# A change to a kernel

A Trainium2 kernel in raw Bass. Each change is traced through the code before it is run; then its result is given, and at the end why.

## The inputs

The reference program's inputs, by name, type and shape:

~~~text
x: float32 [6250, 128]
src: int32 [200000]
dst: int32 [200000]
edge_attr_2: float32 [200000, 2]
L0_gnn_W1: float32 [258, 128]
L0_gnn_b1: float32 [128]
L0_gnn_gamma: float32 [128]
L0_gnn_beta: float32 [128]
L0_gnn_W2: float32 [128, 128]
L0_gnn_b2: float32 [128]
L1_gnn_W0: float32 [128, 128]
L1_gnn_b0: float32 [128]
L1_gnn_W1: float32 [128, 128]
L1_gnn_b1: float32 [128]
L1_gnn_W2: float32 [128, 128]
L1_gnn_b2: float32 [128]
~~~

## The kernel

This version passes the check below. Parts that the changes do not touch are left out, as marked.

~~~python
import concourse.bass as bass
from concourse import mybir
from contextlib import ExitStack
F32 = mybir.dt.float32
I32 = mybir.dt.int32
BF16 = mybir.dt.bfloat16
U16 = mybir.dt.uint16
ALU = mybir.AluOpType
ACT = mybir.ActivationFunctionType
AX = mybir.AxisListType.X
NODES, EDGES, D, P = 6250, 200000, 128, 128
B = -(-NODES // P)
ROWS = B * P
BN_EPS = LN_EPS = 1e-5
SKIP = 1 << 20
NODE_TILES = B
EPT = 125
EDGE_TILES = EDGES // EPT
COLS = 1597
# ... lines 20 to 26 stand in the diff
HP = (14, 11)
RING = 2 * B * P + 4 * sum(HP) * P
FIRST, LOOPED = 6, 42
BASE = 400
AR, GR = 18, 13
QUARTERS = ((0, 3), (3, 6), (6, 9), (9, 13))
QCELLS = (12, 12, 12, 13)
STRIP = 512
def general_path(nc, sem, t, out):
    x, src, dst, attr = t["x"], t["src"], t["dst"], t["attr"]
    w1, b1, gamma, beta, w2, b2 = t["w1"], t["b1"], t["gamma"], t["beta"], t["w2"], t["b2"]
    conv_w, conv_b = [t["cw0"], t["cw1"], t["cw2"]], [t["cb0"], t["cb1"], t["cb2"]]
    ident_in, lower_in = t["ident_f"], t["lower"]
    ctx = ExitStack()
    with ctx:
        def sb(name, shape, dt=F32):
            return ctx.enter_context(nc.sbuf_tensor("any_" + name, shape, dt))
        def ps(name, shape):
            return ctx.enter_context(nc.psum_tensor("any_" + name, shape, F32))
        def table(name, width=D):
            return nc.dram_tensor("any_" + name, [ROWS, width], F32).ap()
        p_table, q_table = table("p_table"), table("q_table")
        msg_sum, src_count, degree = table("msg_sum"), table("src_count"), table("degree")
        inv_root = table("inv_root")
        x1_table = table("x1_table")
        g_table = [table(f"g_table{c}") for c in range(3)]
        conv_sum = [table(f"conv_sum{c}") for c in range(3)]
        w1_sb = sb("w1_sb", [P, 2, D])
        wa_sb = sb("wa_sb", [P, 2, D])
        w2_sb = sb("w2_sb", [P, D])
        cw_sb = sb("cw_sb", [P, 3, D])
        vec = sb("vec", [P, 7, D])
        B1, GAMMA, BETA, B2, CB = 0, 1, 2, 3, 4
        ident = sb("ident", [P, P])
        lower = sb("lower", [P, P])
        ones = sb("ones", [P, P])
        zeros = sb("zeros", [P, D])
        key_row_i = sb("key_row_i", [P, EPT], I32)
        key_row = sb("key_row", [P, EPT])
        src_i = sb("src_i", [P, 1], I32)
        dst_i = sb("dst_i", [P, 1], I32)
        at = sb("at", [P, 2])
        key_f = sb("key_f", [P, 1])
        equal = sb("equal", [P, EPT])
        earlier = sb("earlier", [P, EPT])
        n_earlier = sb("n_earlier", [P, 1])
        write_f = sb("write_f", [P, 1])
        write_i = sb("write_i", [P, 1], I32)
        from_src = sb("from_src", [P, D])
        from_dst = sb("from_dst", [P, D])
# ... lines 77 to 115 left out
        small += [(vec[:, n, :], v.to_broadcast([P, D])) for n, v in enumerate([b1, gamma, beta, b2, *conv_b])]
        def setup_sync(eng):
            for to, of in small:
                eng.dma_start(to, of).then_inc(loaded, 16)
            eng.wait_ge(preset, 2)
            for t in (msg_sum, src_count, degree):
                what = ones if t is degree else zeros
# ... lines 123 to 131 left out
        def node_pass(name, loads, transposed, weights, compute, stores, rows_last=P, before=None):
            got, done, stored = (sem(f"{name}_{s}") for s in ("got", "done", "stored"))
            if transposed is not None:
                ready, turned, copied, made = (sem(f"{name}_{s}") for s in ("ready", "turned", "copied", "made"))
            def rows(t, i):
                return t[bass.ts(i, P), :]
            def sync(eng):
                with eng.Fori(0, NODE_TILES) as i:
                    for to, of in loads:
                        eng.dma_start(to, rows(of, i)).then_inc(got, 16)
                    wait_then(eng, done, i + 1)
                    for to, of in stores:
                        eng.dma_start(rows(to, i), of).then_inc(stored, 16)
                    wait_then(eng, stored, 16 * len(stores) * (i + 1))
            def vector(eng, chain):
                base = chain.at
                with eng.Fori(0, NODE_TILES) as i:
# ... lines 149 to 153 left out
                    if transposed is not None:
# ... lines 155 to 163 left out
            def tensor(eng):
                if transposed is None:
                    return
                with eng.Fori(0, NODE_TILES) as i:
# ... lines 168 to 170 left out
                    for w, to in zip(weights, (nps, npq)):
                        last = nc.tensor.matmul(to[:, :], nT[:, :], w, start=True, stop=True)
# ... lines 173 to 182 left out
        def inverse_root(c, name, i, to, of, t):
# ... lines 184 to 186 left out
            c(nc.vector.reciprocal(to, t))
            c(nc.vector.tensor_tensor(t, to, to, ALU.mult))
            c(nc.vector.tensor_tensor(t, t, of, ALU.mult))
            c(nc.vector.tensor_scalar(t, t, -0.5, 1.5, ALU.mult, ALU.add))
            c(nc.vector.tensor_tensor(to, to, t, ALU.mult))
        ROOT_STEPS = 5
        def root_service(name, to, of, times):
            before = roots[name] = roots["all"]
            roots["all"] += times
            def scalar(eng):
                with eng.Fori(0, times) as i:
                    eng.wait_ge(root_asked, i + (before + 1))
                    nc.scalar.activation(to, of, ACT.Sqrt).then_inc(rooted, 1)
# ... lines 200 to 202 left out
        def layer_norm(c, a, b, to, sc, name):
# ... lines 204 to 210 left out
            c(nc.vector.tensor_scalar(to, a, sc[:, 2:3], None, ALU.mult))
        LN_STEPS = 7 + ROOT_STEPS
        def edge_pass(name, key, src_rows=None, dst_rows=None, compute=None, sum_to=None, all_sum=False, after=None):
            got, formed, products, updated = (sem(f"{name}_{s}") for s in ("got", "formed", "products", "updated"))
            scattered = sem(f"{name}_scattered") if sum_to is not None else None
            keys = {"src": src, "dst": dst}.get(key)
            key_i = {"src": src_i, "dst": dst_i}.get(key)
            n_loads = 3 + (keys is not None)
            gathers = [(to, tab, idx) for to, tab, idx in
                       ((from_src, src_rows, src_i), (from_dst, dst_rows, dst_i), (row_sum, sum_to, key_i)) if tab is not None]
            gathered = [sem(f"{name}_gathered{n}") for n in range(len(gathers))]
            row_keys = keys.rearrange("(t e) a -> t (e a)", e=EPT) if keys is not None else None
            def sync(eng):
                with eng.Fori(0, EDGE_TILES) as i:
# ... lines 225 to 227 left out
                    if keys is not None:
                        eng.dma_start(key_row_i[0:EPT, :], row_keys[bass.ds(i, 1), :].to_broadcast([EPT, EPT])).then_inc(got, 16)
                    if sum_to is not None:
# ... lines 231 to 233 left out
            def gpsimd(eng):
                with eng.Fori(0, EDGE_TILES) as i:
                    wait_then(eng, got, 16 * n_loads * (i + 1))
                    for (to, tab, idx), landed in zip(gathers, gathered):
                        nc.gpsimd.indirect_dma_start(to[0:EPT, :], None, tab,
# ... lines 239 to 241 left out
                    if sum_to is not None:
# ... lines 243 to 249 left out
            def vector(eng, chain):
                base, steps = chain.at, (compute.steps if compute else 0) + (8 if sum_to is not None else 0)
                with eng.Fori(0, EDGE_TILES) as i:
                    chain.at = base + i * steps
                    e = slice(0, EPT)
                    eng.wait_ge(got, 16 * n_loads * (i + 1))
                    if sum_to is not None:
# ... lines 257 to 271 left out
                    if sum_to is not None:
# ... lines 273 to 282 left out
            def tensor(eng):
                result = compute.result if compute else (from_src if src_rows is not None else ones)
# ... lines 285 to 299 left out
        e = slice(0, EPT)
# ... lines 301 to 324 left out
        def hidden(c):
            edge_h(c)
        hidden.result = h[0]
        def take_mean(c):
            c(nc.vector.tensor_scalar(mean[:, :], total[:, :], 1.0 / EDGES, None, ALU.mult))
        edge_pass("mean", None, p_table, q_table, hidden, all_sum=True, after=take_mean)
# ... lines 331 to 358 left out
        def first_norm(c):
# ... lines 360 to 365 left out
            layer_norm(c, nb[:, :], na[:, :], n_out[:, :], stat, "first")
        root_service("first", root[:, 0:1], stat[:, 1:2], NODE_TILES)
        fence("x1", [node_pass("first_norm", [(nx[:, :], x), (nin[:, :], msg_sum), (ncnt[:, :], src_count)], nin[:, :],
                               [w2_sb[:, :]], first_norm, [(x1_table, n_out[:, :])])])
        def scaled(rows):
# ... lines 371 to 380 left out
        for layer in range(3):
# ... lines 382 to 388 left out
            fence("sums", [edge_pass(f"sums{layer}", "dst", g_table[layer], sum_to=conv_sum[layer])])
# ... lines 390 to 420 left out
def build(nc, t, out):
# ... lines 422 to 424 left out
    lrow_dram = table("lrow_dram", [B, 2, B, P], BF16); arow_dram = table("arow_dram", [B, AR, 4 * GR, P], BF16)
# ... lines 426 to 428 left out
    with outer:
# ... lines 430 to 433 left out
        sb, _ = mk(outer)
        V = nc.vector
# ... lines 436 to 439 left out
        masks = sb("masks", [P, 10])
# ... lines 441 to 444 left out
        S = {n: sem(n) for n in """src_in attr_in const_in weights_in xT_in dv dve_start pe_start ints_done fields_done attr_hi rec_out proj_ready p_done q_done hi res mid low
# ... lines 446 to 455 left out
        fit_sem = lambda n: fit_stack.enter_context(nc.semaphore(n))
        S.update({n: fit_sem(n) for n in """phase2 rows_set dv2 moments_in squared square_used weighed stats_made bn_sqrt bn_rooted bound_ready credits t_ready hf_ready
             mm_done z_hi z_res z_mid z_low sum_done sum_taken credits3 node_done dinv_made dinv_out dinv_in s_scaled s_turned s_copied s_made x_normed x_turned x_copied x_made
             chunk_used y_taken yt_ready tail_done ln_ask ln_root out_ready out_sent dv3 root_a root_b x_in bias_done g_taken""".split()})
        t_in = [fit_sem(f"t_in{u}") for u in range(4)]
        attr_rows = [fit_sem(f"attr_rows{u}") for u in range(2)]
# ... lines 462 to 470 left out
        def newton(link, to, of, t):
            link(V.reciprocal(to, t))
            link(V.tensor_tensor(t, to, to, ALU.mult))
            link(V.tensor_tensor(t, t, of, ALU.mult))
            link(V.tensor_scalar(t, t, -0.5, 1.5, ALU.mult, ALU.add))
            link(V.tensor_tensor(to, to, t, ALU.mult))
# ... lines 477 to 486 left out
        with early:
# ... lines 488 to 490 left out
            prod_raw = sb("prod_raw", [P, 2 * 4 * TPB * B], BF16)
            pf = prod_raw[:].bitcast(F32)[:, 0:ROWS].rearrange("p (b d) -> p b d", b=B)
            acc = early.enter_context(nc.sbuf_tensor("acc", [P, 2 * D], F32))
            pS = early.enter_context(nc.psum_tensor("pS", [P, 512], F32))
# ... lines 495 to 504 left out
            with one:
# ... lines 506 to 528 left out
                orank = in_q3.take(TG * P * 2).rearrange("p (g l u) -> p g l u", g=TG, u=2)
                hot = in_q3.take(B * HT).rearrange("p (k t) -> p k t", k=B)
                scan = in_q3.take(B * HT).rearrange("p (k t) -> p k t", k=B)
                sel = in_q3.take(B * TPB).rearrange("p (k t) -> p k t", k=B)
                hot_p = in_q3.take(TG * B * 2).rearrange("p (g k u) -> p g k u", g=TG, k=B)
                rec = [in_q3.take(NF * TPB).rearrange("p (f t) -> p f t", f=NF) for u in range(2)]
                prod = prod_raw[:].rearrange("p (f g k u) -> p f g k u", f=8, g=TG, u=2)
                in_x1 = Carve(x1_f[:, X1_FREE:].bitcast(BF16))
                scan_mask = in_x1.take(B * HT).rearrange("p (k t) -> p k t", k=B)
# ... lines 538 to 550 left out
                key = sb("key", [P, TPB], BF16); rank = sb("rank", [P, TPB], BF16)
# ... lines 552 to 559 left out
                loads = [(w1[:], t["w1"][0:2 * D, :].rearrange("(a p) d -> p a d", a=2)), (wrep[:], t["wrep"]), (masks[:], t["masks"]),
                         (wa[:, 0, :], t["w1"][2 * D:2 * D + 1, :].to_broadcast([P, D])), (wa[:, 1, :], t["w1"][2 * D + 1:2 * D + 2, :].to_broadcast([P, D])),
                         (cf[1:3, 0:D], t["w1"][2 * D:2 * D + 2, :])]
                loads += [(vec[:, n, :], t[k].to_broadcast([P, D])) for n, k in enumerate(("b1", "gamma", "beta", "b2", "cb0", "cb1", "cb2"))]
# ... lines 564 to 567 left out
                def group(g):
                    return range(4 * g, min(4 * g + 4, B))
                def sp_1(sp):
                    for to, of in ((src_i, t["src_t"]), (dst_i, t["dst_t"]), (samp_i[:], t["samp"])):
                        sp.dma_start(to, of).then_inc(S["src_in"], 16)
                    sp.dma_start(attr_f, t["attr_t"]).then_inc(S["attr_in"], 16)
                    for to, of in consts:
                        sp.dma_start(to, of).then_inc(S["const_in"], 16)
                    sp.wait_ge(S["dve_start"], CLEARED)
                    for to, of in loads:
                        sp.dma_start(to, of).then_inc(S["weights_in"], 16)
# ... lines 579 to 582 left out
                    def load_rec(c, u):
                        col = offs[0:1, bass.ds(c, 1)] if not isinstance(c, int) else offs[0:1, c:c + 1]
                        at = nc.values_load(col, engines=[mybir.EngineType.SP], min_val=0, max_val=LAST_START, skip_runtime_bounds_check_because="a count of samples, times their distance")
                        sp.dma_start(rec[u], rec_dram[:, bass.ds(at, P * TPB)].rearrange("f (p t) -> p f t", p=P)).then_inc(rec_in[u], 16)
                    load_rec(0, 0)
                    load_rec(1, 1)
                    for g in range(13):
                        w, u, rows = in_group[g], g % 2, slice(g * 512, g * 512 + in_group[g] * P)
                        put(sp, S["p_done"], g + 1)
                        sp.dma_start(pq_dram[0, rows, :].rearrange("(b p) d -> p b d", p=P), pst[u][:, 0:w, :]).then_inc(proj_out[u], 16)
                        put(sp, S["q_done"], g + 1)
                        sp.dma_start(pq_dram[1, rows, :].rearrange("(b p) d -> p b d", p=P), qst[u][:, 0:w, :]).then_inc(proj_out[u], 16)
                        put(sp, S["low"], 2 * g + 2)
                        sp.dma_start(q3_dram[:, 4 * g:4 * g + w, :, :], q3st[u][:, 0:w, :, :]).then_inc(proj_out[u], 16)
                    def step(s, m, par, bkt, h_, a_, y_, st_):
                        if isinstance(s, int) and s == B:
# ... lines 599 to 601 left out
                        if bkt and not (isinstance(s, int) and (s == 0 or s == B - 1)):
                            put(sp, S["prod_ready"], s)
                            load_rec(s + 1, 1 - par)
                        if y_:
                            if not (isinstance(s, int) and s < 5):
                                put(sp, S["gq_ready"], s - 4)
                            rows = slice((s - 3) * P, (s - 2) * P) if isinstance(s, int) else bass.ds((s - 3) * P, P)
                            sp.dma_start(qp[1 - par], pq_dram[:, rows, :].rearrange("a p d -> p a d")).then_inc(qp_in[1 - par], 16)
                        if h_:
                            one = slice(s - 1, s) if isinstance(s, int) else bass.ds(s - 1, 1)
# ... lines 612 to 615 left out
                        if a_:
                            two = slice(s - 2, s - 1) if isinstance(s, int) else bass.ds(s - 2, 1)
# ... lines 618 to 626 left out
                def pool_1(pool):
                    def step(s, m, par, bkt, h_, a_, y_, st_):
                        if a_:
                            diagonal = abuf[par][:, s - 2:s - 1, :] if isinstance(s, int) else abuf[par][:, bass.ds(s - 2, 1), :]
# ... lines 631 to 650 left out
                def pe_1(pe):
# ... lines 652 to 655 left out
                    def project(g, par, need):
# ... lines 657 to 659 left out
                        for w, bank in ((0, pA[par]), (1, pY[par])):
                            for k in range(in_group[g]):
                                last = nc.tensor.matmul(bank[:, k * P:(k + 1) * P], xT[:, (g * 4 + k) * P:(g * 4 + k + 1) * P], w1[:, w, :], start=True, stop=True)
# ... lines 663 to 667 left out
                    def neighbours(s, par, half):
                        c, u = s - 2, par
                        for g in range(*HALVES[half]):
                            n = c * 13 + g
                            bank = pA[(g + u) % 2]
                            if not (isinstance(s, int) and n < 2):
                                pe.wait_ge(S["a_ready"], n - 1)
                            for k, b in enumerate(group(g)):
                                at = b - 4 * HALVES[half][0]
                                last = nc.tensor.matmul(bank[:, k * P:(k + 1) * P], hs[half][:, at // 2, :, at % 2], hd[half][:, at // 2, :, at % 2], start=True, stop=True)
                            last.then_inc(S["pa_ready"], 1)
                            for b in group(g):
# ... lines 680 to 685 left out
                    def y_group(s, par, g):
                        for b in group(g):
# ... lines 688 to 690 left out
                    def both(s, par, half, a_, y_):
                        if a_:
                            pe.wait_ge(S["hsd_ready"], (s - 2) * 2 + (half + 1))
                            if half == 0 and not (isinstance(s, int) and s < 3):
                                pe.wait_ge(S["t_read"], s - 2)
                        groups = neighbours(s, par, half) if a_ else range(*HALVES[half])
                        for g in groups:
                            if y_:
                                if g == 0:
                                    pe.wait_ge(S["a_final"], s - 2)
                                    if not (isinstance(s, int) and s < 5):
                                        pe.wait_ge(S["r_ready"], s - 4)
                                y_group(s, par, g)
                    def step(s, m, par, bkt, h_, a_, y_, st_):
                        if bkt:
                            pe.wait_ge(S["hot_ready"], s + 1)
                            if not (isinstance(s, int) and s == 0):
                                pe.wait_ge(S["cells_ready"], s)
                            for i in range(TPB):
                                last = nc.tensor.matmul(pbk[:, BASE:BASE + B], upper[:], hot_p[:, i // 2, :, i % 2], start=i == 0, stop=i == TPB - 1)
                            last.then_inc(S["base_ready"], 1)
                        if h_:
                            pe.wait_ge(S["cells_ready"], s)
                            if not (isinstance(s, int) and s < 2):
# ... lines 715 to 721 left out
                        if bkt:
                            pe.wait_ge(S["prod_ready"], s + 1)
                            pe.wait_ge(S["orank_ready"], s + 1)
                            for i in range(TPB):
                                last = nc.tensor.matmul(pbk[:, 0:8 * B], orank[:, i // 2, :, i % 2], prod[:, :, i // 2, :, i % 2], start=i == 0, stop=i == TPB - 1)
# ... lines 727 to 732 left out
                def act_1(act):
# ... lines 734 to 737 left out
                    for n, (f, of) in enumerate(((0, src_b), (2, src_i), (1, dst_b), (3, dst_i))):
                        act.wait_ge(S["ints_done"], n + 1)
                        nc.scalar.activation(recw[:, f, :], of, ACT.Identity, bias=(zero_col if f == 1 else one_col)[:, 0:1]).then_inc(S["fields_done"], 1)
# ... lines 741 to 743 left out
                    for g in range(14):
                        if g < 13:
# ... lines 746 to 751 left out
                            nc.scalar.activation(p3[:, 4 * g:4 * g + w, 0, :], pst[u][:, 0:w, :], ACT.Copy).then_inc(S["hi"], 1)
                            act.wait_ge(S["q_done"], g + 1)
                            nc.scalar.activation(q3st[u][:, 0:w, 0, :], qst[u][:, 0:w, :], ACT.Copy).then_inc(S["hi"], 1)
# ... lines 755 to 760 left out
                    def evacuate(s, m, par):
                        c, u = s - 2, par
                        if not (isinstance(s, int) and s < 4):
                            act.wait_ge(a_out[u], 16 * (m - 1))
                            act.wait_ge(S["y_ready"], s - 3)
                        for g in range(13):
                            w = len(group(g))
                            act.wait_ge(S["pa_ready"], c * 13 + (g + 1))
                            nc.scalar.activation(abuf[u][:, 4 * g:4 * g + w, :], pA[(g + u) % 2][:, 0:w * P].rearrange("p (b d) -> p b d", d=P), ACT.Copy).then_inc(S["a_ready"], 1)
                    def step(s, m, par, bkt, h_, a_, y_, st_):
# ... lines 771 to 773 left out
                        if h_:
                            act.wait_ge(S["turned"], s)
                            if not (isinstance(s, int) and s < 3):
# ... lines 777 to 780 left out
                        if bkt:
                            act.wait_ge(S["prod_used"], s + 1)
                            if not (isinstance(s, int) and s < 2):
# ... lines 784 to 786 left out
                            nc.scalar.activation(lo_all[:, :, s:s + 1] if isinstance(s, int) else lo_all[:, :, bass.ds(s, 1)], got[:, 0:1, :].rearrange("p f b -> p b f"), ACT.Copy)
                            nc.scalar.activation(cells[par][:, 0:8, 0:B], got, ACT.Copy).then_inc(S["cells_ready"], 1)
                    drive(act, step)
                def dve_1(dve):
# ... lines 791 to 795 left out
                    for to, v in ((one_col[:], 1.0), (zero_col[:], 0.0), (ones_f[:], 1.0), (onesb[:], 1.0), (scan_mask, 1.0), (cf[:], 0.0), (zerob[:], 0.0), (acc[:], 0.0)):
                        link(V.memset(to, v))
# ... lines 798 to 842 left out
                    link(V.tensor_scalar(wr[0], wb[0], masks[:, 0:1], None, ALU.mult))
                    link(V.scalar_tensor_tensor(out=wr[1], in0=wb[1], scalar=masks[:, 1:2], in1=wr[0], op0=ALU.mult, op1=ALU.add))
                    link(V.scalar_tensor_tensor(out=wv[:], in0=wb[2], scalar=masks[:, 2:3], in1=wr[1], op0=ALU.mult, op1=ALU.add))
                    for i in range(15):
# ... lines 847 to 858 left out
                        if 0 <= i - 1 < 13:
                            g, w, u = i - 1, in_group[i - 1], (i - 1) % 2
                            dve.wait_ge(S["hi"], 2 * g + 1)
                            V.tensor_tensor(rp[u][:, 0:w, :], pst[u][:, 0:w, :], p3[:, 4 * g:4 * g + w, 0, :], ALU.subtract).then_inc(S["res"], 1)
                            dve.wait_ge(S["hi"], 2 * g + 2)
# ... lines 864 to 866 left out
                    for j, (x_, y_) in enumerate(((0, 0), (0, 1), (1, 1))):
# ... lines 868 to 883 left out
                    def one_hot(to, of, pairs_):
                        dims = [P, pairs_, P, 2]
                        return V.tensor_tensor(to, iota_lo[:].unsqueeze(1).to_broadcast(dims), of.unsqueeze(2).to_broadcast(dims), ALU.is_equal)
                    def slot_hots(s, par, half):
                        c, u = s - 1, 1 - par
                        dve.wait_ge(S["cells_ready"], s)
                        if not (isinstance(s, int) and s < 2):
                            dve.wait_ge(S["hsd_used"], c * 2 + (half - 1))
                        cols = slice(4 * HALVES[half][0], 4 * HALVES[half][0] + 2 * HP[half])
# ... lines 893 to 895 left out
                    def step(s, m, par, bkt, h_, a_, y_, st_):
                        u = par
                        base, done = (n1[0] if isinstance(s, int) else s * LINKS + (loop_base[0] - FIRST * LINKS)), [0]
# ... lines 899 to 906 left out
                        def product(f):
                            dims = [P, TG, B, 2]
                            return V.tensor_tensor(prod[:, f, :, :, :], hot_p, rec[u][:, 2 + f, :].rearrange("p (g u) -> p g u", u=2).unsqueeze(2).to_broadcast(dims), ALU.mult)
                        def stat(k):
# ... lines 911 to 921 left out
                            if k == 3:
                                after(last_r[0])
                                dve.wait_ge(qp_in[u], 16 * (m - 1))
                                if not (isinstance(s, int) and s < 6):
                                    dve.wait_ge(S["gq_ready"], s - 5)
                                here = in_degree[:, s - 4:s - 3] if isinstance(s, int) else in_degree[:, bass.ds(s - 4, 1)]
                                V.tensor_tensor(r_in[u], rc, Y_[:, 2 * D:3 * D], ALU.add)
                                V.tensor_copy(into[u][:], here).then_inc(S["r_ready"], 1)
                        def edge_totals():
                            b = s - 2
                            T_ = pX[:, 0:7]
                            here = in_degree[:, b:b + 1] if isinstance(s, int) else in_degree[:, bass.ds(b, 1)]
# ... lines 934 to 936 left out
                        if bkt:
                            dve.wait_ge(rec_in[u], 16 * (m + 1))
                            block = iota_c[:, s:s + 1] if isinstance(s, int) else iota_c[:, bass.ds(s, 1)]
                            keyed = mark(V.scalar_tensor_tensor(out=key[:], in0=rec[u][:, 1, :], scalar=block, in1=rec[u][:, 0, :], op0=ALU.is_equal, op1=ALU.mult))
                            after(keyed)
                            dims = [P, TG, B, 2]
                            V.tensor_tensor(hot_p, iota_blk[:].unsqueeze(1).to_broadcast(dims), key[:].rearrange("p (g u) -> p g u", u=2).unsqueeze(2).to_broadcast(dims), ALU.is_equal).then_inc(S["hot_ready"], 1)
                            dims = [P, B, TG, 2]
                            hotted = mark(V.tensor_tensor(hot[:, :, 2:].rearrange("p k (g u) -> p k g u", u=2), iota_blk[:].unsqueeze(2).to_broadcast(dims), key[:].rearrange("p (g u) -> p g u", u=2).unsqueeze(1).to_broadcast(dims), ALU.is_equal))
                            dve.wait_ge(S["hot_ready"], s + 1)
                            if not (isinstance(s, int) and s == 0):
# ... lines 948 to 960 left out
                                stat(1)
                            after(selected)
                            first = mark(V.tensor_tensor(sel[:, 0:24, :], sel[:, 0:24, :], sel[:, 25:49, :], ALU.add))
                            if st_:
                                stat(2)
                            after(first)
                            second = mark(V.tensor_tensor(sel[:, 0:12, :], sel[:, 0:12, :], sel[:, 13:25, :], ALU.add))
                            if st_:
                                stat(3)
                            after(second)
                            with nc.allow_low_precision(reason="one term of each sum is not zero, and a rank up to 128 is exact"):
                                ranked = mark(V.tensor_reduce(out=rank[:], in_=sel[:, 0:13, :].rearrange("p k t -> p t k"), op=ALU.add, axis=AX))
                            after(ranked)
                            one_hot(orank, rank[:].rearrange("p (g u) -> p g u", u=2), TG).then_inc(S["orank_ready"], 1)
                        elif st_:
                            for k in range(4):
                                stat(k)
                        if h_:
                            slot_hots(s, par, 0)
                        if a_:
                            edge_totals()
                        if h_:
                            slot_hots(s, par, 1)
                        if isinstance(s, int):
                            n1[0] += done[0]
                            loop_base[0] = n1[0]
                        else:
                            assert done[0] == LINKS
                            n1[0] = loop_base[0] + LINKS * LOOPED
                    loop_base = [0]
                    drive(dve, step)
                    V.tensor_scalar(deg_all[:], in_degree[:], 1.0, None, ALU.add).then_inc(S["t_read"], 1)
                    dve.wait_ge(S["pe_start"], CLOSED)
                    link(V.tensor_reduce(out=placed[:], in_=counts[:, :, 6], op=ALU.add, axis=AX))
                    V.memset(dummy[:], 0.0).then_inc(S["dve_start"], 1)
                    dve.wait_ge(S["pe_start"], ALL_PLACED)
                    V.tensor_scalar(fits[:], pbk[:, 0:1], float(EDGES) - 0.5, None, ALU.is_gt).then_inc(S["fits_ready"], 1)
                    dve.wait_ge(S["fits_ready"], 1)
                phase_one = (sp_1, pool_1, pe_1, act_1, dve_1)
            two = ExitStack()
            with two:
                sb, ps = mk(two)
                T = [prod_raw[:, k * 24 * P:k * 24 * P + 2 * QCELLS[k] * P].rearrange("p (f s) -> p f s", f=2) for k in range(4)]
                ring_h = ring_f[:, B * 130:B * 130 + BW * P // 2].bitcast(BF16)
                PAIRS = (6, 6, 6, 7)
                hotf = [ring_h[:, k * 12 * P:(k * 12 + 2 * PAIRS[k]) * P].rearrange("p (g l u) -> p g l u", l=P, u=2) for k in range(4)]
                res = [ring_f[:, B * 130 + BW * P // 2 + u * 512:B * 130 + BW * P // 2 + min(u * 512 + 512, 2176)].rearrange("p (c d) -> p c d", d=D) for u in range(5)]
                x1_free = x1_f[:, X1_FREE:]
                zb = [x1_free[:, u * 768:min(u * 768 + 768, 3264)].bitcast(BF16).rearrange("p (c m d) -> p c m d", m=3, d=D) for u in range(5)]
# ... lines 1010 to 1016 stand in the diff
                banks = [ph[u][:, :] for u in range(4)] + [pS[:, 0:P]]
                st = ps("st", [P, 512])
                def which(g):
                    return 4 if g == 12 else g % 4
                def users(b, g):
                    return b * 13 + (0 if g == 12 else g - 4 if g < 4 else g - 3)
                def bank_free(eng, s, b, g):
                    if not (isinstance(b, int) and b == 0 and (g < 4 or g == 12)):
                        eng.wait_ge(s, users(b, g))
                def each_block(eng, one_block, unroll):
                    one_block(0, 0, 0)
                    with eng.Fori(0, (B - 1) // unroll) as k:
                        for h in range(unroll):
                            one_block(k * unroll + (1 + h), k * (unroll // 2) + (1 + h) // 2, (1 + h) % 2)
                def sp_2(sp):
                    sp.wait_ge(S["rows_set"], 1)
                    def attributes(b, u):
                        rows = arow_dram[b:b + 1] if isinstance(b, int) else arow_dram[bass.ds(b, 1)]
                        for k in range(4):
                            n = 13 if k == 0 else 12
                            sp.dma_start(at_rows[u][32 * k:32 * k + AR, 0:n, :], rows.rearrange("a f (g k) s -> k (a f) g s", k=4)[k][:, 0:n, :]).then_inc(attr_rows[u], 16)
                    def quarter(b, k):
                        c0 = 4 * QUARTERS[k][0]
                        rows = lrow_dram[b:b + 1] if isinstance(b, int) else lrow_dram[bass.ds(b, 1)]
                        sp.dma_start(T[k], rows[:, :, c0:c0 + QCELLS[k], :].rearrange("a f c s -> a f (c s)").to_broadcast([P, 2, QCELLS[k] * P])).then_inc(t_in[k], 16)
                    attributes(0, 0)
                    sp.wait_ge(S["square_used"], 7)
                    for k in range(4):
                        quarter(0, k)
                    with sp.Fori(0, (B - 1) // 2) as i:
                        for h in range(2):
                            b = i * 2 + h
                            put(sp, S["mm_done"], b * 13 + 1)
                            attributes(b + 1, 1 - h)
                            for k in range(4):
                                put(sp, S["mm_done"], b * 13 + QUARTERS[k][1])
                                quarter(b + 1, k)
                def pool_2(pool):
                    pool.wait_ge(S["rows_set"], 1)
                def pe_2(pe):
                    pe.wait_ge(S["moments_in"], 1)
                    pe.wait_ge(S["pf_in"], 16)
                    for i in range(7):
                        pe.wait_ge(S["squared"], i + 1)
                        for j in range(7):
                            nc.tensor.matmul(pSum[0][0:3, 0:D], mom[:, 7 * i + j, :], pf[:, 7 * i + j, :], start=i == j == 0, stop=i == j == 6)
                            last = nc.tensor.matmul(pSum[1][0:3, 0:D], mom[:, 7 * i + j, :], psq[i % 2][:, j, :], start=i == j == 0, stop=i == j == 6)
                        last.then_inc(S["square_used"], 1)
                    nc.tensor.matmul(st[:, 0:2 * D], ones_f[:], acc[:], start=True, stop=False)
                    pe.wait_ge(S["weighed"], 1)
                    nc.tensor.matmul(st[:, D:2 * D], ones_f[0:3, :], xs[0:3, 0:D], start=False, stop=False)
# ... lines 1068 to 1092 stand in the diff
                                q = k
                        if g == QUARTERS[q][0]:
                            pe.wait_ge(S["hf_ready"], b * 4 + (q + 1))
                        if g == 0 and not (isinstance(b, int) and b < 2):
                            pe.wait_ge(S["sum_taken"], b - 1)
                        pe.wait_ge(S["z_low"], b * 13 + (g + 1))
                        for k, c in enumerate(group(g)):
                            at = c - 4 * QUARTERS[q][0]
# ... lines 1101 to 1114 stand in the diff
                    for i in range(7):
                        if i >= 2:
                            act.wait_ge(S["square_used"], i - 1)
                        nc.scalar.activation(psq[i % 2][:], pf[:, 7 * i:7 * i + 7, :], ACT.Square).then_inc(S["squared"], 1)
                    act.wait_ge(S["bn_sqrt"], 1)
                    nc.scalar.activation(bt[1][:], bt[0][:], ACT.Sqrt).then_inc(S["bn_rooted"], 1)
                    act.wait_ge(S["rows_set"], 1)
                    def middle(b, g):
                        w = len(group(g))
                        act.wait_ge(S["z_res"], b * 13 + (g + 1))
                        nc.scalar.activation(zb[which(g)][:, 0:w, 1, :], res[which(g)][:, 0:w, :], ACT.Copy).then_inc(S["z_mid"], 1)
                    def one_block(b, m, u):
                        for g in range(13):
                            w = len(group(g))
                            act.wait_ge(S["mm_done"], b * 13 + (g + 1))
                            bank_free(act, S["sum_done"], b, g)
                            nc.scalar.activation(zb[which(g)][:, 0:w, 0, :], banks[which(g)][:, 0:w * P].rearrange("p (c d) -> p c d", d=D), ACT.Relu).then_inc(S["z_hi"], 1)
                            if g >= 1:
                                middle(b, g - 1)
                            elif not (isinstance(b, int) and b == 0):
                                middle(b - 1, 12)
                    each_block(act, one_block, 2)
                    middle(B - 1, 12)
                def dve_2(dve):
                    n2 = [0]
                    def link(ins):
                        n2[0] += 1
                        ins.then_inc(S["dv2"], 1)
                        dve.wait_ge(S["dv2"], n2[0])
                    link(V.tensor_copy(mom[:, :, 0:1], counts[:, :, 6:7]))
                    splits = counts[:, :, 0:6].rearrange("p b (i c) -> p b c i", c=2)
                    for c in range(2):
                        link(V.tensor_reduce(out=mom[:, :, 1 + c], in_=splits[:, :, c, :], op=ALU.add, axis=AX))
                    V.memset(dummy2[:], 0.0).then_inc(S["moments_in"], 1)
                    link(V.tensor_copy(s_all[:, :, D:D + 1], mom[:, :, 0:1]))
                    for u in range(2):
                        link(V.memset(at_rows[u], 1.0))
                    V.memset(dummy2[:], 0.0).then_inc(S["rows_set"], 1)
                    dve.wait_ge(S["square_used"], 7)
                    for u in range(2):
                        link(V.tensor_tensor(xs[0:3, u * D:(u + 1) * D], cf[0:3, u * D:(u + 1) * D], pSum[u][0:3, 0:D], ALU.mult))
                    V.memset(dummy2[:], 0.0).then_inc(S["weighed"], 1)
                    dve.wait_ge(S["stats_made"], 1)
                    mean, e2, t2 = bt[2], bt[3], neg_g
                    link(V.tensor_scalar(mean[:], st[:, 0:D], 1.0 / EDGES, None, ALU.mult))
                    link(V.tensor_tensor(e2[:], quad[:], st[:, D:2 * D], ALU.add))
                    link(V.tensor_scalar(e2[:], e2[:], 1.0 / EDGES, None, ALU.mult))
                    link(V.tensor_tensor(t2[:], mean[:], mean[:], ALU.mult))
                    link(V.tensor_tensor(e2[:], e2[:], t2[:], ALU.subtract))
                    link(V.tensor_scalar(bt[0][:], e2[:], 0.0, BN_EPS, ALU.max, ALU.add))
                    V.memset(dummy2[:], 0.0).then_inc(S["bn_sqrt"], 1)
                    dve.wait_ge(S["bn_rooted"], 1)
                    newton(link, alpha[:], bt[0][:], bt[1][:])
                    link(V.tensor_tensor(bt[1][:], vec[:, 1, :], sgn[:], ALU.mult))
                    link(V.tensor_scalar(bt[1][:], bt[1][:], 1e-20, None, ALU.max))
                    link(V.tensor_tensor(alpha[:], alpha[:], bt[1][:], ALU.mult))
                    link(V.reciprocal(bt[1][:], alpha[:]))
                    link(V.tensor_tensor(bt[1][:], bt[1][:], vec[:, 2, :], ALU.mult))
                    link(V.tensor_tensor(neg_g[:], bt[1][:], mean[:], ALU.subtract))
                    link(V.tensor_copy(nb[0][:], neg_g[:]))
                    link(V.tensor_tensor(bt[0][:], neg_g[:], nb[0][:], ALU.subtract))
                    link(V.tensor_copy(nb[1][:], bt[0][:]))
                    link(V.tensor_tensor(bt[1][:], bt[0][:], nb[1][:], ALU.subtract))
                    link(V.tensor_copy(nb[2][:], bt[1][:]))
# ... lines 1179 to 1187 stand in the diff
                        if not (isinstance(b, int) and b == 0):
                            dve.wait_ge(S["sum_done"], b * 13 + (QUARTERS[k][1] - 13))
                        dims = [P, PAIRS[k], P, 2]
                        cols = slice(4 * QUARTERS[k][0], 4 * QUARTERS[k][0] + 2 * PAIRS[k])
                        own = lo_all[:, b:b + 1, cols] if isinstance(b, int) else lo_all[:, bass.ds(b, 1), cols]
                        own = own.rearrange("p a (g u) -> p (a g) u", u=2).unsqueeze(2)
                        V.tensor_tensor(hotf[k], iota_lo[:].unsqueeze(1).to_broadcast(dims), own.to_broadcast(dims), ALU.is_equal).then_inc(S["hf_ready"], 1)
                    def left(b, g):
                        w, u = len(group(g)), which(g)
                        dve.wait_ge(S["z_hi"], b * 13 + (g + 1))
                        V.scalar_tensor_tensor(out=res[u][:, 0:w, :], in0=banks[u][:, 0:w * P].rearrange("p (c d) -> p c d", d=D), scalar=0.0, in1=zb[u][:, 0:w, 0, :], op0=ALU.max, op1=ALU.subtract).then_inc(S["z_res"], 1)
                    def low(b, g):
                        w, u = len(group(g)), which(g)
                        dve.wait_ge(S["z_mid"], b * 13 + (g + 1))
                        V.tensor_tensor(zb[u][:, 0:w, 2, :], res[u][:, 0:w, :], zb[u][:, 0:w, 1, :], ALU.subtract).then_inc(S["z_low"], 1)
                    def take_sum(b, u):
                        dve.wait_ge(S["sum_done"], b * 13 + 13)
                        to = s_all[:, b:b + 1, 0:D] if isinstance(b, int) else s_all[:, bass.ds(b, 1), 0:D]
                        V.tensor_reduce(out=to.rearrange("p a d -> p (a d)"), in_=pSum[u][:, 0:3 * D].rearrange("p (m d) -> p d m", m=3), op=ALU.add, axis=AX).then_inc(S["sum_taken"], 1)
                    def one_block(b, u, last):
                        for g in range(13):
                            left(b, g)
                            if g >= 1:
                                low(b, g - 1)
                            elif not (isinstance(b, int) and b == 0):
                                low(b - 1, 12)
                            if g == 3 and not (isinstance(b, int) and b == 0):
                                quarter(b, 3)
                            if g == 4 and not (isinstance(b, int) and b == 0):
                                take_sum(b - 1, 1 - u)
                            if g in (6, 9, 12) and not last:
                                quarter(b + 1, (g - 6) // 3)
                    for k in range(4):
                        quarter(0, k)
                    one_block(0, 0, False)
                    with dve.Fori(0, (B - 3) // 2) as i:
                        for h in range(2):
                            one_block(i * 2 + (1 + h), (1 + h) % 2, False)
                    one_block(B - 2, (B - 2) % 2, False)
                    one_block(B - 1, (B - 1) % 2, True)
                    low(B - 1, 12)
                    take_sum(B - 1, (B - 1) % 2)
                phase_two = (sp_2, pool_2, pe_2, act_2, dve_2)
        three = ExitStack()
        with three:
            sb, ps = mk(three)
            dinv_row = sb("dinv_row", [P, ROWS]); dinv_col = sb("dinv_col", [P, B]); dc = [sb(f"dc{u}", [P, B]) for u in range(2)]; dr = [sb(f"dr{u}", [B, P]) for u in range(3)]
            g3 = [p3, sb("g3_1", [P, B, 3, D], BF16)]
            ring = [ring_raw[:, u * 3584:(u + 1) * 3584].rearrange("p (k b d) -> p k b d", k=4, b=7) for u in range(7)]
            s_in = s_all
# ... lines 1238 to 1252 left out
            def sp_3(sp):
                for to, of in loads3:
                    sp.dma_start(to, of, allow_slow_non_contiguous=True).then_inc(S["x_in"], 16)
# ... lines 1256 to 1271 left out
            def pe_3(pe):
# ... lines 1273 to 1299 left out
                def tail(c, n, nb):
                    pe.wait_ge(S["bias_done"], n + 1)
                    pe.wait_ge(S["g_taken"], n + 1)
                    for m in range(nb):
                        sl = slice(m * P, (m + 1) * P)
# ... lines 1305 to 1366 left out
            def dve_3(dve):
# ... lines 1368 to 1402 left out
                def scale_split(lk, to, j, nb):
                    G0, R0, R1 = ga[:, 0:nb, :], gb[:, 0:nb, :], gc[:, 0:nb, :]
                    dst = lambda m: to[:, bass.ds(j * 4, nb), m, :]
# ... lines 1406 to 1413 left out
                def node_groups(j, nb, next_nb, before, k0):
# ... lines 1415 to 1432 left out
                    if before is not None:
# ... lines 1434 to 1522 left out
def host_arrays(x, src, dst, edge_attr_2, L0_gnn_W1, L0_gnn_b1, L0_gnn_gamma, L0_gnn_beta, L0_gnn_W2, L0_gnn_b2,
# ... lines 1524 to 1538 left out
    masks = np.zeros((P, 10), np.float32)
    for j in range(3):
        masks[:, j] = (p % 32 < AR) & (p % 32 // 6 == j)
        masks[:, 3 + j] = p % 32 == AR + j
    for k in range(4):
        masks[:, 6 + k] = p // 32 == k
    samp = np.full(P * SAMP, ROWS, np.int32)
    samp[:-(-EDGES // SAMP_STEP)] = np.asarray(dst)[::SAMP_STEP]
    return dict(
# ... lines 1548 to 1553 left out
        x=xr, xT=np.ascontiguousarray(xr.T), w1=np.asarray(L0_gnn_W1), wrep=wrep, masks=masks,
# ... lines 1555 to 1570 left out
~~~

## The check

Each version is built for the chip and then run in the instruction-level simulator with its race detector on. The run must end, and the outputs must be finite and agree with the reference within bounds. A version can fail by a data race, a semaphore race, a deadlock, NaN or inf, wrong values, a read of memory that it has not written, or a refusal by the build. The simulator fills memory that was never written with NaN and refuses most reads of bytes that still belong to an earlier tile.

## Change 1, to the kernel above

~~~diff
--- before.py
+++ after.py
@@ -20,7 +20,8 @@
 EP = P * COLS
 NF = 10
 TPB = 34
-TG, HT = TPB // 2, TPB + 2
+TG = TPB // 2
+HT = TPB + 2
 SAMP, SAMP_STEP = 98, 16
 LAST_START = (-(-EDGES // SAMP_STEP) - 1) * SAMP_STEP
 BW = B + 1
@@ -1010,7 +1011,7 @@
                 at_rows = [x1_free[:, 3264 + u * GR * P // 2:3264 + (u + 1) * GR * P // 2].bitcast(BF16).rearrange("p (g s) -> p g s", g=GR) for u in range(2)]
                 mom = sb("mom", [P, B, 3]); xs = sb("xs", [4, 2 * D])
                 psq = [sb(f"psq{u}", [P, 7, D]) for u in range(2)]
-                wvb = sb("wvb", [P, 4, D], BF16); neg_g = sb("neg_g", [P, D]); bt = [sb(f"bt{u}", [P, D]) for u in range(4)]
+                wvb = sb("wvb", [P, D], BF16); neg_g = sb("neg_g", [P, D]); bt = [sb(f"bt{u}", [P, D]) for u in range(4)]
                 nb = [sb(f"nb{u}", [P, D], BF16) for u in range(3)]
                 ph = [ps(f"ph{u}", [P, 512]) for u in range(4)]
                 pSum = [ps(f"pSum{u}", [P, 512]) for u in range(2)]
@@ -1068,25 +1069,35 @@
                     nc.tensor.matmul(st[:, D:2 * D], ones_f[0:3, :], xs[0:3, D:2 * D], start=False, stop=True).then_inc(S["stats_made"], 1)
                     pe.wait_ge(S["q3_in"], 16)
                     pe.wait_ge(S["bound_ready"], 1)
-                    def hidden(b, m, u, g):
-                        if g == 0:
+                    def part_of(g):
+                        return [k for k, (lo, hi) in enumerate(QUARTERS) if lo <= g < hi][0]
+                    def hidden(b, m, u, first, second):
+                        if first == 0:
                             pe.wait_ge(attr_rows[u], 64 * (m + 1))
-                        for k, (lo, hi) in enumerate(QUARTERS):
-                            if lo <= g < hi:
-                                q = k
-                        if g == QUARTERS[q][0]:
-                            pe.wait_ge(S["t_ready"], b * 4 + (q + 1))
-                        bank_free(pe, S["z_res"], b, g)
-                        bank = banks[which(g)]
-                        for k, c in enumerate(group(g)):
-                            nc.tensor.matmul(bank[:, k * P:(k + 1) * P], at_rows[u][:, g, :], wvb[:, k, :], start=True, stop=False)
+                        for g in (first, second):
+                            if g is not None:
+                                if g == QUARTERS[part_of(g)][0]:
+                                    pe.wait_ge(S["t_ready"], b * 4 + (part_of(g) + 1))
+                                bank_free(pe, S["z_res"], b, g)
+                        def attributes(g, k):
+                            nc.tensor.matmul(banks[which(g)][:, k * P:(k + 1) * P], at_rows[u][32 * k:32 * k + 32, g, :], wvb[32 * k:32 * k + 32, :], start=True, stop=False)
+                        def nodes(g, k, last_cell):
+                            bank, q, c = banks[which(g)], part_of(g), 4 * g + k
                             at = (c - 4 * QUARTERS[q][0]) * P
                             p_b = p3[:, b:b + 1, :, :] if isinstance(b, int) else p3[:, bass.ds(b, 1), :, :]
                             for m3 in range(3):
                                 nc.tensor.matmul(bank[:, k * P:(k + 1) * P], T[q][:, 0, at:at + P], p_b[:, :, m3, :].rearrange("p a d -> p (a d)"), start=False, stop=False)
                             for m3 in range(3):
                                 last = nc.tensor.matmul(bank[:, k * P:(k + 1) * P], T[q][:, 1, at:at + P], q3[:, c, m3, :], start=False, stop=m3 == 2)
-                        last.then_inc(S["mm_done"], 1)
+                            if last_cell:
+                                last.then_inc(S["mm_done"], 1)
+                        for k in range(len(group(first))):
+                            attributes(first, k)
+                            if second is not None:
+                                attributes(second, (k + 1) % 4)
+                            nodes(first, k, k == len(group(first)) - 1)
+                            if second is not None:
+                                nodes(second, (k + 1) % 4, k == 3)
                     def sums(b, u, g):
                         for k, (lo, hi) in enumerate(QUARTERS):
                             if lo <= g < hi:
@@ -1101,14 +1112,15 @@
                             last = nc.tensor.matmul(pSum[u][:, 0:3 * D], hotf[q][:, at // 2, :, at % 2], zb[which(g)][:, k, :, :].rearrange("p m d -> p (m d)"), start=c == 0, stop=c == B - 1)
                         last.then_inc(S["sum_done"], 1)
                     def one_block(b, m, u):
-                        for g in range(13):
-                            hidden(b, m, u, g)
-                            if g >= 3:
-                                sums(b, u, g - 3)
-                            elif not (isinstance(b, int) and b == 0):
-                                sums(b - 1, 1 - u, 10 + g)
+                        for g in range(0, 13, 2):
+                            hidden(b, m, u, g, g + 1 if g < 12 else None)
+                            for h in (g, g + 1)[:1 if g == 12 else 2]:
+                                if h >= 4:
+                                    sums(b, u, h - 4)
+                                elif not (isinstance(b, int) and b == 0):
+                                    sums(b - 1, 1 - u, 9 + h)
                     each_block(pe, one_block, 16)
-                    for g in (10, 11, 12):
+                    for g in (9, 10, 11, 12):
                         sums(B - 1, (B - 1) % 2, g)
                 def act_2(act):
                     act.wait_ge(S["pf_in"], 16)
@@ -1179,9 +1191,7 @@
                     link(V.scalar_tensor_tensor(out=bt[0][:], in0=nb[0][:], scalar=masks[:, 3:4], in1=wv[:], op0=ALU.mult, op1=ALU.add))
                     link(V.scalar_tensor_tensor(out=bt[1][:], in0=nb[1][:], scalar=masks[:, 4:5], in1=bt[0][:], op0=ALU.mult, op1=ALU.add))
                     link(V.scalar_tensor_tensor(out=bt[0][:], in0=nb[2][:], scalar=masks[:, 5:6], in1=bt[1][:], op0=ALU.mult, op1=ALU.add))
-                    for k in range(4):
-                        last = V.tensor_scalar(wvb[:, k, :], bt[0][:], masks[:, 6 + k:7 + k], None, ALU.mult)
-                    last.then_inc(S["bound_ready"], 1)
+                    V.tensor_copy(wvb[:], bt[0][:]).then_inc(S["bound_ready"], 1)
                     def quarter(b, k):
                         dve.wait_ge(t_in[k], b * 16 + 16)
                         V.tensor_scalar(T[k], T[k], pid1[:, 0:1], None, ALU.is_equal).then_inc(S["t_ready"], 1)
~~~

### Trace

1. The hunks, in order.
- Constants: `TG, HT` split over two lines, values 17 and 36 unchanged.
- `wvb` shrinks from `[P, 4, D]` to `[P, D]`, bf16.
- `hidden` handles two groups. The attribute matmul takes 32-partition slices of `at_rows[u]` and `wvb`; writes alternate between `banks[which(first)]` and `banks[which(second)]`. Touches `t_ready`, `z_res`, `mm_done`.
- `one_block` on TensorE walks pairs (0,1)…(10,11),(12). `sums` lags by 4 instead of 3; the tail is 9 to 12. Touches `sum_done`, `z_low`, `hf_ready`, `sum_taken`.
- VectorE: one `tensor_copy(wvb[:], bt[0][:])` replaces four masked products and carries `bound_ready`.

2. Values of the attribute product. Before, `wvb[:, k, :]` was `bt[0]` times `masks[:, 6 + k]`, which is `p // 32 == k`, so only partitions 32k to 32k+31 contributed. Now `at_rows[u][32 * k:32 * k + 32, g, :]` meets `wvb[32 * k:32 * k + 32, :]`, the same 32 terms with the same bf16 rounding. `at_rows` is fully written by `memset(at_rows[u], 1.0)`; group 12 uses only k = 0, loaded with `n = 13`. The copy follows a `link` on `bt[0]`, and TensorE keeps `pe.wait_ge(S["bound_ready"], 1)`. The removed loop held no waits. The sums are the same.

3. Operand legality. Both operands start at partition 0, 32, 64 or 96, with K = 32, M = 128, N = 128, fp32 output from partition 0. The Trainium skill, "TensorE: Matmul & The Clock Gate", states that the row tile follows the operands' start partition and lists those four positions. Stationary and moving operands start on the same partition for every k, including 96 at k = 3.

4. Cell coverage. First group: cells 0,1,2,3. Second group: `(k + 1) % 4` gives 1,2,3,0. Second groups are odd and at most 11, so four cells wide; `len(group(first))` is 4 whenever a second exists, and 1 for g = 12 (cell 48). For g = 3, cell 0: c = 12, q = 1, `at` = 0. For g = 11, cell 3: c = 47, q = 3, `at` = 11·128, inside 13·128. Each cell is computed once.

5. Written-bits. Can a `start=True` cut an open group? The Trainium skill, "PSUM — Partial Sum Buffer", states that a first matmul clears the bits of its whole bank and leaves the data. Pair (0,1), k = 0: start in `ph0` cell 0, start in `ph1` cell 1, six adds in `ph0` cell 0, six adds in `ph1` cell 1. The next start in `ph0` comes at k = 1, after cell 0 is closed. `which(g)` and `which(g + 1)` always differ, so each bank has one open group at a time.

6. Row tiles in one bank. The same page warns that writes from different row tiles of one tiling mode collide in one bank and quadrant. The adjacent 32-row matmuls are `attributes(first, k)` on tile k and `attributes(second, (k + 1) % 4)` on the next tile, and they target different banks. Two 32-row writes into one bank, such as `ph0` at k = 0 and k = 1, are separated by twelve 128-row matmuls, each occupying all row groups, including the tile just used. No semaphore stands between them. Matmuls start and end in program order (step 3's page), so the first 32-row write has ended before the intervening ones end. How a 128-row matmul directly next to a 32-row one in the same bank is classed, the Trainium skill does not say beyond limiting the collision to one tiling mode. This is the thinnest margin found.

7. Meaning of `mm_done`. The first group increments at k = 3, then the second, so the count is still b·13 + g + 1 for group g. `put(sp, S["mm_done"], b * 13 + QUARTERS[k][1])` reloads `T[k]` at 3, 6, 9, 13. At 3, group 2 is complete; group 3 is still running but reads `T[1]`. At 9, group 9 still reads `T[3]` only. `attributes(b + 1, 1 - h)` at b·13 + 1 overwrites the buffer of block b − 1, already finished. The body of `put` is left out. When ScalarE reads the first bank, TensorE finishes cell 0 in the second bank, a different one.

8. Bank reuse. Both `bank_free` waits precede the pair. Pair (4,5) needs `z_res` ≥ b·13 + 1 and + 2, that is `left` of groups 0 and 1, which follow the Relu reads through `z_hi`. Pair (0,1) needs b·13 − 4 and − 3, groups 8 and 9 of the previous block. Group 12 needs b·13. For b = 0 groups 0 to 3 and 12 skip the wait. Readers are finished before each start.

9. Cycle through ScalarE? Relu g waits for `sums(g − 4)`; `sums(j)` needs `low(j)`, which follows `left(j + 1)` and `middle(j)`, both after Relu j + 1. TensorE order in block b:
- Pair (0,1), then sums(b−1, 9, 10). Sum 10 needs Relu 11, which needs sum 7, issued after pair (10,11).
- Pair (2,3) needs `left(b−1, 11)`, available. Sum 11 needs Relu 12 (`sum_done` ≥ (b−1)·13). Sum 12 needs Relu (b,0), which needs b·13 − 4, sum 8, issued after group 12.
- Pair (4,5), sums 0, 1. Sum 1 needs Relu 2, needing b·13 − 2, sum (b−1, 10), done.
- Pair (6,7) needs `left(3)`, Relu 3, sum (b−1, 11), done. Sum 3 needs Relu 4, sum 0, done.
- Pair (8,9) needs `left(5)`, Relu 5, sum 1. Sum 5 needs Relu 6, sum 2.
- Pair (10,11) needs `left(7)`, sum 3. Sum 7 needs Relu 8, sum 4.
- Group 12, sum 8 needs Relu 9, sum 5.
Every requirement points backwards in TensorE's stream.

10. Cycle through VectorE's `quarter` and `take_sum`? `quarter(b, 3)` at g = 3 waits `sum_done` ≥ b·13, sum (b−1, 12), issued after pair (2,3) and needing only `low(b − 1, 12)` at g = 0. `quarter(b + 1, 0)` at g = 6 waits for sum 2, `quarter(b + 1, 1)` at g = 9 for sum 5; Relu 6 and Relu 9 already required these. `quarter(b + 1, 2)` at g = 12 waits for sum 8, whose `low(8)` came at g = 9. `t_ready` is now awaited one group early: pair (2,3) needs b·4 + 2, raised at g = 9 of block b − 1; pair (8,9) needs b·4 + 4, raised at g = 3, with `t_in[3]` depending on `mm_done` b·13. `take_sum` at g = 4 waits b·13, met. None blocks a producer it depends on.

11. Counts at the ends. Block 0 issues sums 0 to 8; later blocks issue 9 to 12 of the previous block and then 0 to 8; the tail adds 9 to 12 for b = 48. The total is 49·13 = 637, in group order. The tail is fed by `middle(B - 1, 12)` and `low(B - 1, 12)`. `pSum[u]` restarts at sum 0 behind the unchanged `sum_taken` wait. SBUF use falls.

12. Forecast. Values, written-bits, semaphore counts and the wait graph close on printed lines. The remaining possibilities, in order: a bank conflict reported for the 32-row matmuls, then a refusal of the operands starting at partition 96; neither follows from the code. The riskiest new access is the row-tiled write in `attributes`, closed by `banks[which(g)]` differing inside a pair and by the `nodes` matmuls between same-bank row tiles. The version is expected to pass.

Verdict before the run: it passes the check (chance of passing: 64 in 100).

### Result

The version failed with a data race.

~~~text
PsumBankConflict: PSUM bank conflict (core 0): PE WRITE(ph0) and the earlier PE WRITE(ph0) both use PSUM bank 1, partitions 0-31, and nothing orders them: the earlier instruction is PE instruction #13533 and engine PE is only synchronized with PE instructions through #13532. PSUM collision: two Tensor Engine matmuls from different row tiles (stationary operands at SBUF partitions 0 and 32, tiling mode 32x128) write the same PSUM bank quadrant (partitions 0-127 and 0-127) without ordering. The PE array runs different row tiles of one tiling mode concurrently; on trn2 this is NRT error 1004 (PSUM_COLLISION) at 4 or more fp32 columns per matmul and silently wrong sums at 1-2 columns.
Prior Instruction I-4945 :  PE Matmult wait:S[t_ready]>=1 out=[dt.float32@ph0_set:[[512, 128], [1, 128]]] in=[dt.bfloat16@wvb_set:[[128, 32], [1, 128]], dt.bfloat16@x1_set+8978:[[12544, 32], [1, 128]]] start_tensor_calc=True stop_tensor_calc=False tile_size=(32, 128) tile_position=(0, 0) 
Current Instruction I-4959 :  PE Matmult out=[dt.float32@ph0_set+128:[[512, 128], [1, 128]]] in=[dt.bfloat16@wvb_set+4096:[[128, 32], [1, 128]], dt.bfloat16@x1_set+410386:[[12544, 32], [1, 128]]] start_tensor_calc=True stop_tensor_calc=False tile_size=(32, 128) tile_position=(32, 0) 
~~~

## Trying a fix

Step 6 weighed this pair, `ph0` at k = 0 and k = 1: tile (0, 0), then (32, 0), with only full-row matmuls between and no wait. A repair must keep each bank to one row tile. Storing group g at tile g % 4 does, since `which(g)` follows g % 4.

~~~diff
--- before.py
+++ after.py
@@ -1035,6 +1035,6 @@
                         rows = arow_dram[b:b + 1] if isinstance(b, int) else arow_dram[bass.ds(b, 1)]
                         for k in range(4):
-                            n = 13 if k == 0 else 12
-                            sp.dma_start(at_rows[u][32 * k:32 * k + AR, 0:n, :], rows.rearrange("a f (g k) s -> k (a f) g s", k=4)[k][:, 0:n, :]).then_inc(attr_rows[u], 16)
+                            sp.dma_start(at_rows[u][32 * k:32 * k + AR, 0:12, :].rearrange("p (q c) s -> p q (c s)", c=4), rows[:, :, 0:48, :].rearrange("a f (q k c) s -> k (a f) q (c s)", k=4, c=4)[k]).then_inc(attr_rows[u], 16)
+                        sp.dma_start(at_rows[u][0:AR, 12:13, :], rows[:, :, 48:49, :].rearrange("a f c s -> (a f) c s")).then_inc(attr_rows[u], 16)
                     def quarter(b, k):
                         c0 = 4 * QUARTERS[k][0]
@@ -1074,5 +1074,5 @@
                     def hidden(b, m, u, first, second):
                         if first == 0:
-                            pe.wait_ge(attr_rows[u], 64 * (m + 1))
+                            pe.wait_ge(attr_rows[u], 80 * (m + 1))
                         for g in (first, second):
                             if g is not None:
@@ -1081,5 +1081,6 @@
                                 bank_free(pe, S["z_res"], b, g)
                         def attributes(g, k):
-                            nc.tensor.matmul(banks[which(g)][:, k * P:(k + 1) * P], at_rows[u][32 * k:32 * k + 32, g, :], wvb[32 * k:32 * k + 32, :], start=True, stop=False)
+                            r = 32 * (g % 4)
+                            nc.tensor.matmul(banks[which(g)][:, k * P:(k + 1) * P], at_rows[u][r:r + 32, g - g % 4 + k, :], wvb[r:r + 32, :], start=True, stop=False)
                         def nodes(g, k, last_cell):
                             bank, q, c = banks[which(g)], part_of(g), 4 * g + k
~~~

Groups 0 to 11 pair bank g % 4 with tile g % 4, and group 12 pairs `pS` with tile 0, so no hidden bank sees two row tiles. Slots `g - g % 4 + k` run 0 to 11, plus 12 on tile 0, matching the loads. Five transfers per block make 80. The risks are the regrouped access pattern in the build, and a deeper fault in the new pair order or the 32-row form that this message hid. Chance of passing: 83 in 100.

The patched version passed the check.

The run confirms that giving each `ph` bank one 32-row tile removes the reported pair; it was not run on a chip. The patch cures the fault. "Only full-row matmuls between" is false: `attributes(second, 1)`, a 32-row matmul into `ph1`, stands there too. "A repair must keep each bank to one row tile" is too strong: a semaphore wait in the `for k` loop of `hidden`, on the completion of the earlier 32-row matmul into that bank, would also order the pair. The patch gives up four loads per block for five.

## Why change 1 failed

The rule that decides the case comes from the Trainium skill, "PSUM — Partial Sum Buffer": different row tiles may not access one bank at once, and software must synchronise them. The original kernel used 128-row operands with a masked `wvb[:, k, :]`, so this product had no 32-row tiles. An actual overlap raises error 1004 on a chip at 4 or more fp32 columns per matmul, as here, and gives silently wrong sums at 1-2 columns. Whether these two writes overlap across the matmuls between them is not run and not settled.

The trace in hindsight. Step 6 closed the pair with "the first 32-row write has ended before the intervening ones end". That orders ends against ends. The case needs the first write's end before the second's start, and in-order starts and ends do not give that. The cited page's demand for software synchronisation between row tiles, set against the wait-free `for k` loop in `hidden`, pointed to a data race.

The step placed its "thinnest margin" on a 128-row matmul beside a 32-row one in one bank. The patched version keeps that and is not flagged. Step 12's "neither follows from the code" is false for the bank conflict, and its claim that the write in `attributes` is closed by the `nodes` matmuls between same-bank row tiles repeats step 6's error. Its second candidate, operands at partition 96, remains in the patched version at `g % 4` = 3 and builds. The semaphore counts of steps 7 to 11 recount correctly.

To carry over. When a change slices matmul operands into 32-partition row tiles, list for each PSUM bank every row tile that writes it, adjacent or not. Two different row tiles of one tiling mode that write the same 32-partition quadrant of one bank need a wait that covers the earlier matmul's completion, an explicit drain, or separate banks; intervening matmuls in program order did not count as ordering in this check.
